# A change to a kernel

A Trainium2 kernel in raw Bass. Each change is traced through the code before it is run; then its result is given, and at the end why.

## The inputs

The reference program's inputs, by name, type and shape:

~~~text
x: float32 [16, 100, 512]
ctx_2048: float32 [16, 361, 512]
mask_BxS2_bk0: bool [16, 361]
g_xattn: float32 [1]
g_ffn: float32 [1]
L0_xattn_norm_w: float32 [512]
L0_xattn_wq: float32 [512, 512]
L0_xattn_wk: float32 [512, 512]
L0_xattn_wv: float32 [512, 512]
L0_xattn_wo: float32 [512, 512]
L0_xattn_wg: float32 [512, 512]
L0_ffn_gate_up_packed: int32 [2816, 64]
L0_ffn_gate_up_scales: float16 [4, 2816]
L0_ffn_down_packed: int32 [512, 176]
L0_ffn_down_scales: float16 [11, 512]
~~~

## The kernel

This version passes the check below. Parts that the changes do not touch are left out, as marked.

~~~python
from contextlib import ExitStack
import numpy as np
import concourse.bass as bass
from concourse import mybir
F32, F32R, BF16, F16 = mybir.dt.float32, mybir.dt.float32r, mybir.dt.bfloat16, mybir.dt.float16
I32, I16, U8 = mybir.dt.int32, mybir.dt.int16, mybir.dt.uint8
ALU = mybir.AluOpType
ACT = mybir.ActivationFunctionType
AXIS_X = mybir.AxisListType.X
B, L, D = 16, 100, 512
M = 361
HEADS, HD = 16, 32
KT = D // 128
NB = 4
GROUPS = B // NB
GT = NB * L
HG = 4
HPG = HEADS // HG
TAIL = 96
KC = NB * TAIL
CHUNK = 128
CHUNKS = KC // CHUNK
STEPS = HEADS
SEGMENTS = (((0, 96, 0), (96, 32, 1)), ((0, 64, 0), (64, 64, 1)), ((0, 32, 0), (32, 32, 1), (64, 64, 1)))
VW = HD + 2
# ... lines 26 to 43 left out
def build(nc, x, ctx_tail, ctx_full, mask, mask_tail, g_xattn, g_ffn, norm_w, wq, wk, wv, wo, wg,
          packed, gu_scales, dn_scales, identity, shifts, x1_dram, gu_dram, dn_dram, out):
    es = ExitStack()
    with es:
        def sem(name):
            return es.enter_context(nc.semaphore(name))
        def sb(stack, name, shape, dt):
            return stack.enter_context(nc.sbuf_tensor(name, shape, dt))
        ident = sb(es, "ident", [128, 128], F32)
# ... lines 53 to 57 left out
        tanhs = sb(es, "tanhs", [128, 2], F32)
        halfpow = sb(es, "halfpow", [128, 4], F32)
        coef_a = sb(es, "coef_a", [128, B], F32)
        tailsdo = sb(es, "tailsdo", [1, 1], I32)
        headmax = sb(es, "headmax", [1, 1], F32)
# ... lines 63 to 78 left out
        scale = sb(phase_a, "scale", [128, 2 * D], F16)
# ... lines 80 to 88 left out
        vb = [sb(phase_a, f"vb_{half}", [128, CHUNKS, 2, HEADS * VW], F32R) for half in ("hi", "lo")]
        mraw = sb(phase_a, "mraw", [128, KC], U8)
        mb = sb(phase_a, "mb", [128, KC], BF16)
        ones = sb(phase_a, "ones", [128, L], BF16)
# ... lines 93 to 97 left out
        flags = sb(phase_a, "flags", [B, 2], F32)
        flagdiag = sb(phase_a, "flagdiag", [B, 2, B], BF16)
        weight("wo")
        xa = sb(phase_a, "xa", [L, 2, D], F32)
        maskall = sb(setup_a, "maskall", [B, M], U8)
# ... lines 103 to 146 left out
        bank = [es.enter_context(nc.psum_tensor(f"bank{i}", [128, 512], F32)) for i in range(8)]
        SC, PT, PV = bank[2:6], bank[6], bank[7]
        FLAGS = bank[7]
        s_ident = sem("identity_loaded")
        s_shift, s_scales = sem("shifts_loaded"), sem("gate_up_scales_loaded")
        s_mask = sem("mask_loaded")
        s_normw = sem("norm_w_loaded")
        s_gates = sem("gate_scalars_loaded")
        s_w = {name: sem(f"{name}_loaded") for name in ("wq", "wk", "wv", "wg", "wo")}
        s_x = [sem(f"x_loaded{b}") for b in range(NB)]
        s_x1st = [sem(f"x1_stored{b}") for b in range(NB)]
        s_ctx, s_mraw = sem("ctx_loaded"), sem("tail_mask_loaded")
        s_whole = {name: sem(f"{name}_hi_done") for name in s_w}
        s_split = {name: sem(f"{name}_split") for name in s_w}
        s_setup = sem("dve_setup")
        s_tanh = sem("gates_tanh")
        s_flags = sem("flags_spread")
        s_pconst, s_vones = sem("pool_consts"), sem("value_blocks_set")
# ... lines 165 to 170 left out
        s_pj, s_pjhi, s_pjlo = sem("projected"), sem("projection_hi"), sem("projection_lo")
# ... lines 172 to 202 left out
        HI, LO = 0, 1
# ... lines 204 to 239 left out
        PASSES = ((HI, HI), (HI, LO), (LO, HI))
        def product(out_ap, lhs, rhs, tiles):
            last = None
            for t in range(tiles):
                for p, (a, b) in enumerate(PASSES):
# ... lines 245 to 251 stand in the diff
        LOOP_FROM, AHEAD, SCORES_AT = 6, 2, 2
        IN_STEPS = []
        for i in range(LOOP_FROM, LOOP_FROM + STEPS):
            IN_STEPS += ([f"S{(i // HPG + 1) % HG}"] if i % HPG == SCORES_AT else []) + BESIDE[i % STEPS]
        USERS = IN_STEPS[IN_STEPS.index("X0"):] + IN_STEPS[:IN_STEPS.index("X0")]
        OF_LAST = [n for n in USERS if n[0] in "GTO" and n not in IN_STEPS[:IN_STEPS.index("X0")] and n != "T0"]
        OF_LAST += [n for n in ("S2", "S3") if n not in IN_STEPS[:IN_STEPS.index("X0")]]
        CYCLE = [n for n in USERS if n[0] != "S"]
        SPLIT_JOBS = [n for n in CYCLE if n[0] in "XQKABT"]
# ... lines 261 to 266 left out
        FIRST_CYCLE = HEAD + [n for n in CYCLE if n not in OF_LAST and n not in HEAD]
        LAST_CYCLE = [n for n in CYCLE if n in OF_LAST]
        SPLIT_OF_LAST = sum(n[0] == "T" for n in OF_LAST)
        def order(c):
# ... lines 271 to 285 stand in the diff
            if isinstance(c, int) and c in (0, GROUPS):
                before = len(SPLIT_JOBS) * c - SPLIT_OF_LAST if c else 0
                return before + [n for n in order(c) if n in SPLIT_JOBS].index(name) + 1
            return len(SPLIT_JOBS) * c - SPLIT_OF_LAST + SPLIT_JOBS.index(name) + 1
        def owner(c, name):
            return c - 1 if name in OF_LAST else c
        def exists(c, name):
            return not isinstance(c, int) or (1 <= c if name in OF_LAST else 0 <= c < GROUPS)
        def before_in_bank(c, name, number):
            while True:
                at = users(c).index(name) if name else len(users(c))
# ... lines 297 to 300 left out
                if isinstance(c, int) and c < 0:
                    return None
        def beside(g, i):
            jobs = [(g + (i >= LOOP_FROM and IN_STEPS.index(n) >= IN_STEPS.index("X0")), n) for n in BESIDE[i]]
            return [job for job in jobs if exists(*job)]
        def step_ahead(g, i):
            g, i = (g, i + AHEAD) if i + AHEAD < STEPS else (g + 1, i + AHEAD - STEPS)
            return [(g, i)] if not isinstance(g, int) or g < GROUPS else []
        def scores_at(g, i):
            if i % HPG != SCORES_AT:
                return []
            g, hg = (g, i // HPG + 1) if i // HPG + 1 < HG else (g + 1, 0)
            return [(g, hg)] if not isinstance(g, int) or g < GROUPS else []
        def last_step(g, i):
            return (g, i - 1) if i else (g - 1, STEPS - 1)
        def value_cols(name, vh, rows, blk):
            c, half = int(name[1]), "AB".index(name[0])
            cols = slice(HPG * 2 * VW * half, HPG * 2 * VW * (half + 1))
            return vb[vh][rows, c, blk, cols].rearrange("p (h w) -> p h w", w=VW)[:, :, 0:HD]
        def tails_do(engine):
            engine.wait_ge(s_setup, SETUP)
            return engine.value_load(tailsdo[0:1, 0:1], min_val=0, max_val=1)
        FULL_JOBS = [f"V{c}" for c in range(CHUNKS)] + ["X"] + [f"{k}{hg}" for hg in range(HG) for k in "KQT"]
        def full_count(b, name):
            return len(FULL_JOBS) * b + FULL_JOBS.index(name) + 1
        SETUP = 8
        FJ, FO = bank[0], bank[1]
        @block.sync
# ... lines 329 to 347 stand in the diff
            sp.dma_start(shift[:, :], shifts).then_inc(s_shift, 16)
            sp.dma_start(scale16[:, :], gu_scales).then_inc(s_scales, 16)
            def load_residual(g, b):
                sp.dma_start(xa[:, b % 2, :], x[bass.ds(NB * g + b, 1)].rearrange("o t d -> (o t) d")).then_inc(s_xa[b % 2], 16)
            def load_tokens(g, b):
                sp.wait_ge(s_pj, split_count(g, f"X{b}"))
# ... lines 354 to 416 left out
            def full_loads(b):
                sp.dma_start(ctx_raw[:, :, 0:M], ctx_full[bass.ds(b, 1)].rearrange("o k p c -> p (o k) c")).then_inc(f_load, 16)
                sp.dma_start(xa[:, 0, :], x[bass.ds(b, 1)].rearrange("o t d -> (o t) d")).then_inc(f_load, 16)
                sp.dma_start(mraw[:, 0:M], mask[bass.ds(b, 1), :].broadcast_to([128, M])).then_inc(f_load, 16)
# ... lines 421 to 424 left out
            def cycle(g, last=False):
                for i in range(LOOP_FROM, LOOP_FROM + STEPS):
# ... lines 427 to 437 left out
                    elif i == CONTEXT_AT:
                        sp.wait_ge(s_pj, split_count(GROUPS - 1, "X3"))
# ... lines 440 to 463 left out
            with sp.If(tails_do(sp)):
# ... lines 465 to 474 left out
                sp.wait_ge(s_pj, split_count(GROUPS - 1, "B2"))
                load_gate_up(range(0, 4))
                sp.wait_ge(s_pj, split_count(GROUPS - 1, "Q3"))
                load_gate_up(range(4, 5))
                sp.wait_ge(s_pj, split_count(GROUPS - 1, "K3"))
# ... lines 480 to 499 left out
            with sp.Else():
                sp.wait_ge(s_pjlo, len(HEAD))
# ... lines 502 to 523 left out
        def _(pool):
            nc.gpsimd.memset(halfpow[:, :], -0.5).then_inc(s_pconst, 1)
            nc.gpsimd.memset(ones[:, :], 1.0).then_inc(s_pconst, 1)
            def mask_bias(g):
                wait_apart(pool, s_mraw, 16 * (g + 1))
                if not isinstance(g, int) or g:
                    wait_apart(pool, s_sc, STEPS * g)
                nc.gpsimd.tensor_scalar(mb[:, :], mraw[:, :], 1.0, MASKED, ALU.subtract, ALU.mult).then_inc(s_mb, 1)
            def ctx_lo(g, k):
                pool.wait_ge(s_ctxhi, KT * g + k + 1)
                nc.gpsimd.tensor_tensor(ctxT[LO][:, k, :], ctx_raw[:, k, :], ctxT[HI][:, k, :].bitcast(F32),
# ... lines 535 to 539 left out
            def step(g, i, last=False):
                if last and i == STATS_AT:
                    ffn_rstd(0)
                if not last:
                    for b in NORM_AT.get(i, ()):
                        layer_pow(g + 1, b)
                    for k in CTX_AT.get(i, ()):
                        ctx_lo(g + 1, k)
                    if i == MASK_AT:
                        mask_bias(g + 1)
            def weight_lo(name, k):
                pool.wait_ge(s_whole[name], k + 1)
# ... lines 552 to 561 stand in the diff
                                 1.0).then_inc(s_vones, 1)
            wait_apart(pool, s_vones, VALUES_SET)
# ... lines 564 to 572 stand in the diff
            def hidden_lo(j, t):
                n = FT * j + t
                pool.wait_ge(s_hhi, n + 1)
                cols = ring(TG * j, TG)
                nc.gpsimd.tensor_tensor(hT[t][LO][:, cols], hidden[n % 2][:, :], hT[t][HI][:, cols].bitcast(F32), ALU.subtract)\
                  .then_inc(s_hlo, 1)
            def gate_sum(j, t):
# ... lines 580 to 582 left out
                nc.gpsimd.tensor_tensor(a[:, :], a[:, :], b[:, :], ALU.add).then_inc(s_gate_sum, 1)
            def up_sum(j, t):
# ... lines 585 to 587 left out
                nc.gpsimd.tensor_tensor(a[:, :], a[:, :], b[:, :], ALU.add).then_inc(s_up_sum, 1)
# ... lines 589 to 627 left out
            with pool.Else():
# ... lines 629 to 631 left out
                pool.wait_ge(f_pow, B)
# ... lines 633 to 638 left out
        def _(act):
            def weight_hi(name, k):
                if k == 0:
                    act.wait_ge(s_w[name], 16)
                src = raw[name][:, k, :]
                if name in ("wq", "wg"):
                    nc.scalar.activation(W[name][HI][:, k, :], src, ACT.Copy, scale=normw[:, k:k + 1]).then_inc(s_whole[name], 1)
                else:
                    nc.scalar.activation(W[name][HI][:, k, :], src, ACT.Copy).then_inc(s_whole[name], 1)
            def ctx_hi(g, k):
                if k == 0:
                    act.wait_ge(s_ctx, 16 * (g + 1))
                    if not isinstance(g, int) or g:
                        act.wait_ge(s_pj, split_count(g - 1, "K3"))
                nc.scalar.activation(ctxT[HI][:, k, :], ctx_raw[:, k, :], ACT.Copy).then_inc(s_ctxhi, 1)
            def job_hi(c, name):
                n = int(name[1])
                src = job_bank(c, name)
                if name[0] == "G":
                    act.wait_ge(s_g, NB * owner(c, name) + n + 1)
                    if not isinstance(owner(c, name), int) or owner(c, name):
                        act.wait_ge(s_x1st[n], 16 * owner(c, name) + 16)
                    nc.scalar.activation(gate[n][:, :], src[0:L, :], ACT.Tanh, scale=0.5).then_inc(s_gate, 1)
                    return
                act.wait_ge(s_pj, split_count(c, name))
                if name[0] in "AB":
                    for first, count, blk in SEGMENTS[n]:
                        rows = slice(first, first + count)
                        last = nc.scalar.activation(value_cols(name, HI, rows, blk),
                                                    src[rows, 0:HALF].rearrange("p (h d) -> p h d", d=HD), ACT.Copy)
                elif name[0] == "X":
                    last = nc.scalar.activation(xT[HI][:, :, L * n:L * n + L],
                                                src[:, 0:KT * L].rearrange("p (k t) -> p k t", k=KT), ACT.Copy)
                elif name[0] == "Q":
                    last = nc.scalar.activation(qT[HI][:, :], src[:, 0:GT], ACT.Copy, scale=HD ** -0.5)
                elif name[0] == "K":
                    last = nc.scalar.activation(kT[HI][:, :], src[:, 0:KC], ACT.Copy)
                else:
                    last = nc.scalar.activation(oT[HI][:, n, :], src[:, 0:GT], ACT.Copy)
                last.then_inc(s_pjhi, 1)
            def exp_step(g, i):
                n = STEPS * g + i
                act.wait_ge(s_max, n + 1)
                if not isinstance(n, int) or n >= 2:
                    act.wait_ge(s_pt, n - 1)
                for b in range(NB):
                    cols = slice(TAIL * b, TAIL * b + TAIL)
                    last = nc.scalar.activation(probs[i % 2][:, cols], SC[i % HPG][0:L, cols], ACT.Exp, bias=nmax[:, i % 4, b:b + 1])
                last.then_inc(s_exp, 1)
            def probsT_hi(g, i):
# ... lines 689 to 692 left out
                nc.scalar.activation(pT[i % 2][HI][:, :, :].rearrange("k c t -> k (c t)"), PT[:, 0:CHUNKS * L],
                                     ACT.Copy).then_inc(s_pthi, 1)
            def step(g, i, last=False):
                probsT_hi(g, i)
                for ahead in step_ahead(g, i):
                    exp_step(*ahead)
                for job in beside(g, i):
                    if job[1][0] != "O":
                        job_hi(*job)
# ... lines 702 to 708 left out
                        act.wait_ge(s_unit, 1)
                    ffn_tile(0, FIRST_AT[i])
                if not last:
                    for k in CTX_AT.get(i, ()):
# ... lines 713 to 718 stand in the diff
                if k >= 2:
                    job_hi(0, f"X{k - 2}")
            for k in range(KT):
                if k < 2:
                    job_hi(0, f"X{k + 2}")
                ctx_hi(0, k)
            for k in range(KT):
                weight_hi("wk", k)
            for k in range(KT):
# ... lines 728 to 737 stand in the diff
                nc.scalar.activation(mT[j % 2][HI][:, :, 128 * m:128 * m + rows],
                                     turned(j, m)[:, 0:KT * rows].rearrange("p (k t) -> p k t", k=KT), ACT.Copy).then_inc(s_mthi, 1)
            def full_hi(b, name):
                act.wait_ge(f_pj, full_count(b, name))
                n = int(name[1:] or 0)
                if name[0] == "V":
                    last = nc.scalar.activation(vb[HI][:, n, 0, :].rearrange("p (h w) -> p h w", w=VW)[:, :, 0:HD],
                                                FJ[:, :].rearrange("p (h d) -> p h d", d=HD), ACT.Copy)
                elif name[0] == "X":
                    last = nc.scalar.activation(xT[HI][:, :, 0:L], FJ[:, 0:KT * L].rearrange("p (k t) -> p k t", k=KT), ACT.Copy)
                elif name[0] == "Q":
                    last = nc.scalar.activation(qT[HI][:, 0:L], FJ[:, 0:L], ACT.Copy, scale=HD ** -0.5)
                elif name[0] == "K":
                    last = nc.scalar.activation(kT[HI][:, :], FJ[:, 0:KC], ACT.Copy)
                else:
                    last = nc.scalar.activation(oT[HI][:, n, 0:L], FJ[:, 0:L], ACT.Copy)
                last.then_inc(f_pjhi, 1)
            def scale_product(j, t, i, k):
# ... lines 756 to 759 left out
                nc.scalar.activation(part[n % 2][i][k][:, :], product_bank(j, t, i, k)[:, 0:TG], ACT.Copy,
                                     scale=scale32[:, t, i, k:k + 1]).then_inc(s_ea, 1)
            def tanh_gate(j, t):
                n = FT * j + t
                act.wait_ge(s_gate_sum, n + 1)
                nc.scalar.activation(tgate[n % 2][:, :], part[n % 2][0][0][:, :], ACT.Tanh, scale=0.5).then_inc(s_tg, 1)
            def hidden_hi(j, t):
# ... lines 767 to 770 left out
                nc.scalar.activation(hT[t][HI][:, ring(TG * j, TG)], hidden[n % 2][:, :], ACT.Copy).then_inc(s_hhi, 1)
# ... lines 772 to 792 left out
            def rest():
# ... lines 794 to 796 left out
                        ffn_tile(j, t)
                for n in tiles_done(FGROUPS, 0):
                    square(n)
                hidden_hi(FGROUPS - 1, FT - 1)
# ... lines 801 to 814 stand in the diff
                    for i in range(LOOP_FROM):
                        step(g + 1, i)
                for i in range(LOOP_FROM, STEPS):
                    step(GROUPS - 1, i, True)
                for part_of in AT_LAST:
                    if part_of == "T3":
                        job_hi(GROUPS, "T3")
                    elif isinstance(part_of, int):
# ... lines 823 to 830 stand in the diff
                    for k in range(KT):
                        last = nc.scalar.activation(ctxT[HI][:, k, 0:M], ctx_raw[:, k, 0:M], ACT.Copy)
                    last.then_inc(f_ctxhi, 1)
                    for name in FULL_JOBS[0:CHUNKS + 1]:
                        full_hi(b, name)
                    for hg in range(HG):
                        full_hi(b, f"K{hg}")
                        full_hi(b, f"Q{hg}")
                        for h in range(HPG):
                            n = HEADS * b + HPG * hg + h
                            act.wait_ge(f_max, n + 1)
                            nc.scalar.activation(probs[0][:, :], SC[h][0:L, 0:KC], ACT.Exp, bias=nmax[:, h, 0:1]).then_inc(f_exp, 1)
                            act.wait_ge(f_pt, n + 1)
                            nc.scalar.activation(pT[0][HI][:, :, :].rearrange("k c t -> k (c t)"), PT[:, 0:CHUNKS * L], ACT.Copy)\
                              .then_inc(f_pthi, 1)
                        full_hi(b, f"T{hg}")
                    act.wait_ge(f_g, b + 1)
                    nc.scalar.activation(gate[0][:, :], FJ[0:L, :], ACT.Tanh, scale=0.5).then_inc(f_gate, 1)
                act.wait_ge(f_gate, B)
# ... lines 850 to 857 left out
        def _(dve):
            nc.vector.memset(mv[:, :, :], 0.0).then_inc(s_setup, 1)
            def weight_lo(name, k):
                dve.wait_ge(s_whole[name], k + 1)
                lo, hi = W[name][LO][:, k, :], W[name][HI][:, k, :].bitcast(F32)
                if name in ("wq", "wg"):
                    last = nc.vector.scalar_tensor_tensor(lo, raw[name][:, k, :], normw[:, k:k + 1], hi, ALU.mult, ALU.subtract)
                else:
                    last = nc.vector.tensor_tensor(lo, raw[name][:, k, :], hi, ALU.subtract)
                last.then_inc(s_split[name], 1)
            def job_lo(c, name):
                n = int(name[1])
                dve.wait_ge(s_pjhi, split_count(c, name))
                src = job_bank(c, name)
                if name[0] in "AB":
                    for first, count, blk in SEGMENTS[n]:
                        rows = slice(first, first + count)
                        last = nc.vector.tensor_tensor(value_cols(name, LO, rows, blk), src[rows, 0:HALF].rearrange("p (h d) -> p h d", d=HD),
                                                       value_cols(name, HI, rows, blk).bitcast(F32), ALU.subtract)
                elif name[0] == "X":
                    last = nc.vector.tensor_tensor(xT[LO][:, :, L * n:L * n + L], src[:, 0:KT * L].rearrange("p (k t) -> p k t", k=KT),
                                                   xT[HI][:, :, L * n:L * n + L].bitcast(F32), ALU.subtract)
                elif name[0] == "Q":
                    last = nc.vector.scalar_tensor_tensor(qT[LO][:, :], src[:, 0:GT], HD ** -0.5, qT[HI][:, :].bitcast(F32),
                                                          ALU.mult, ALU.subtract)
                elif name[0] == "K":
                    last = nc.vector.tensor_tensor(kT[LO][:, :], src[:, 0:KC], kT[HI][:, :].bitcast(F32), ALU.subtract)
                else:
                    last = nc.vector.tensor_tensor(oT[LO][:, n, :], src[:, 0:GT], oT[HI][:, n, :].bitcast(F32), ALU.subtract)
                last.then_inc(s_pjlo, 1)
# ... lines 888 to 900 left out
            def row_max(g, i):
                dve.wait_ge(s_sc, STEPS * g + i + 1)
                nc.vector.tensor_reduce(nmax[:, i % 4, :], SC[i % HPG][0:L, 0:KC].rearrange("t (b k) -> t b k", b=NB),
                                        AXIS_X, ALU.max, negate=True).then_inc(s_max, 1)
# ... lines 905 to 909 left out
            def attn_norm(g, i):
                n, hg, h = STEPS * g + i, i // HPG, i % HPG
# ... lines 912 to 915 left out
                nc.vector.tensor_tensor(o[hg % 2][:, :, HD * h:HD * h + HD], pv[:, :, 0:HD],
                                        rinv[:, i % 4, :].unsqueeze(2).broadcast_to([L, NB, HD]), ALU.mult).then_inc(s_on, 1)
            def output(g, b):
# ... lines 919 to 921 left out
                nc.vector.scalar_tensor_tensor(gate[b][:, :], gate[b][:, :], 1.0, job_bank(g + 1, f"O{b}")[0:L, :],
                                               ALU.add, ALU.mult).then_inc(s_gated, 1)
                dve.wait_ge(s_gated, n + 1)
                dve.wait_ge(s_xa[b % 2], 32 * g + 16 * (b // 2 + 1))
                nc.vector.scalar_tensor_tensor(gate[b][:, :], gate[b][:, :], coef_a[0:L, bass.ds(n, 1)], xa[:, b % 2, :],
                                               ALU.mult, ALU.add).then_inc(s_x1, 1)
            def step(g, i, last=False, cycle=None):
# ... lines 929 to 939 left out
                if not last:
                    for b in NORM_AT.get(i, ()):
# ... lines 942 to 945 left out
                for c, name in beside(g, i):
                    if name[0] == "O":
                        output(c - 1, int(name[1]))
                    elif name[0] != "G":
                        job_lo(c, name)
                if not last:
                    for b in NORM_AT.get(i - 1, ()):
# ... lines 953 to 955 left out
                    if i == min(NORMED_AT):
                        dve.wait_ge(s_ctxlo, KT * GROUPS)
                    ffn_normalise(0, NORMED_AT[i])
                if last and i in TURNED_AT:
# ... lines 960 to 969 stand in the diff
                    job_lo(0, f"X{k - 2}")
            for b in (2, 3):
                job_lo(0, f"X{b}")
# ... lines 973 to 993 stand in the diff
                word, code = words[q % 2], fp4[:, :]
                down = KINDS[q] == "d"
                if stage == 0:
                    dve.wait_ge(s_words[q % 2], 16 * (len(KINDS) // 2 * g + q // 2 + 1))
                    nc.vector.tensor_scalar(word[:, :], word[:, :], shift[:, 0:1], None, ALU.logical_shift_left).then_inc(s_shifted, 1)
                    if down:
                        dve.wait_ge(s_dscale, 16 * (d + 1))
                        nc.vector.tensor_scalar(scale_a[:, :].bitcast(I16), scale[:, :].bitcast(I16), -2, None,
                                                ALU.bitwise_and).then_inc(s_scale, 1)
                elif stage == 1:
# ... lines 1004 to 1006 left out
                    if down:
                        dve.wait_ge(s_scale, d + 1)
                        nc.vector.tensor_tensor(scale[:, :], scale[:, :], scale_a[:, :], ALU.subtract).then_inc(s_scaleb, 1)
# ... lines 1010 to 1012 left out
                elif stage == 3:
# ... lines 1014 to 1016 left out
                    if down:
                        nc.vector.tensor_tensor(left[m % 2][:, :], code.bitcast(F16), scale_a[:, :], ALU.mult).then_inc(s_left, 1)
                    else:
                        nc.vector.tensor_copy(left[m % 2][:, :], code.bitcast(F16)).then_inc(s_left, 1)
                elif down:
# ... lines 1022 to 1024 left out
                    nc.vector.tensor_tensor(left[m % 2][:, :], code.bitcast(F16), scale[:, :], ALU.mult).then_inc(s_left, 1)
            def scales_cast():
                dve.wait_ge(s_shift, 16)
                dve.wait_ge(s_scales, 16)
                nc.vector.tensor_scalar(scale32[:, :, :, :].rearrange("p t i k -> p (t i k)"), scale16[:, :], FP4_UNIT, None,
                                        ALU.mult).then_inc(s_unit, 1)
            def ffn_stats(j, m):
# ... lines 1032 to 1043 left out
                nc.vector.tensor_scalar(var[:, 0:3], mv[:, 0:3, 1], LN_EPS, None, ALU.add).then_inc(s_bln, 1)
# ... lines 1045 to 1077 left out
            def scale_add(j, t, i, k):
# ... lines 1079 to 1082 left out
                nc.vector.scalar_tensor_tensor(onto, product_bank(j, t, i, k)[:, 0:TG], scale32[:, t, i, k:k + 1], onto,
                                               ALU.mult, ALU.add).then_inc(s_ed, 1)
# ... lines 1085 to 1091 left out
            def times_up(j, t):
# ... lines 1093 to 1095 left out
                nc.vector.tensor_tensor(hidden[n % 2][:, :], hidden[n % 2][:, :], part[n % 2][1][0][:, :], ALU.mult).then_inc(s_h, 1)
            def mean_square(n):
                slot, rows = n % 2, OTILES[n]
                dve.wait_ge(s_sq, n + 1)
                nc.vector.tensor_scalar(ms[0:rows, slot:slot + 1], ssq[0:rows, slot:slot + 1], 1.0 / D, RMS_EPS * (2 / FP4_UNIT) ** 2,
                                        ALU.mult, ALU.add).then_inc(s_ms, 1)
            def output_tile(n):
                slot, rows = n % 2, OTILES[n]
                dve.wait_ge(s_rr, n + 1)
                nc.vector.tensor_scalar(coef_y[0:rows, slot:slot + 1], rrms[0:rows, slot:slot + 1], tanhs[0:rows, 1:2], None,
                                        ALU.mult).then_inc(s_cy, 1)
                dve.wait_ge(s_cy, n + 1)
                dve.wait_ge(s_xr[slot], 16 * (n // 2 + 1))
                nc.vector.scalar_tensor_tensor(yo[slot][0:rows, :], bank[6 + slot][0:rows, :], coef_y[0:rows, slot:slot + 1],
                                               xr[slot][0:rows, :], ALU.mult, ALU.add).then_inc(s_yo, 1)
# ... lines 1111 to 1130 left out
            def rest():
# ... lines 1132 to 1136 left out
                times_up(FGROUPS - 1, FT - 1)
                for n in tiles_done(FGROUPS, 0):
                    output_tile(n)
                for n in TILES_BESIDE[FGROUPS]:
# ... lines 1141 to 1153 stand in the diff
                        step(g, i, cycle=g)
                    for i in range(LOOP_FROM):
                        step(g + 1, i, cycle=g)
                for i in range(LOOP_FROM, STEPS):
                    step(GROUPS - 1, i, True)
                for part_of in AT_LAST:
                    if part_of == "H":
                        attn_norm(GROUPS - 1, STEPS - 1)
                    elif part_of == "T3":
                        job_lo(GROUPS, "T3")
                    elif isinstance(part_of, int):
                        ffn_tile(0, part_of)
                    else:
# ... lines 1167 to 1173 stand in the diff
                for half in range(2):
                    nc.vector.memset(ctxT[half][:, :, M:KC].bitcast(F32), 0.0).then_inc(f_ctx, 1)
                for c in range(CHUNKS):
                    nc.vector.memset(vb[HI][:, c, 0, :].rearrange("p (h w) -> p h w", w=VW)[:, :, HD:HD + 1].bitcast(F32), 1.0)\
                      .then_inc(f_ctx, 1)
                nc.vector.memset(mb[:, M:KC], -MASKED).then_inc(f_bias, 1)
                with dve.Fori(0, B) as b:
                    dve.wait_ge(f_load, 48 * b + 48)
                    nc.vector.tensor_scalar(mb[:, 0:M], mraw[:, 0:M], 1.0, MASKED, ALU.subtract, ALU.mult).then_inc(f_bias, 1)
# ... lines 1183 to 1186 left out
                    nc.vector.tensor_scalar(var[0:L, 0:1], mv[0:L, 0, 1:2], 1.0 + RMS_EPS, LN_EPS * RMS_EPS, ALU.mult, ALU.add)\
                      .then_inc(f_ln, 1)
                    dve.wait_ge(f_pow, b + 1)
                    nc.vector.tensor_scalar(xn[:, 0, :], xa[:, 0, :], mv[0:L, 0, 0:1], rstd[0:L, 0:1], ALU.subtract, ALU.mult)\
# ... lines 1191 to 1198 left out
                    for hg in range(HG):
                        full_lo(b, f"K{hg}")
                        full_lo(b, f"Q{hg}")
                        for h in range(HPG):
                            n = HEADS * b + HPG * hg + h
                            dve.wait_ge(f_sc, n + 1)
                            nc.vector.tensor_reduce(nmax[:, h, 0:1], SC[h][0:L, 0:KC], AXIS_X, ALU.max, negate=True).then_inc(f_max, 1)
# ... lines 1206 to 1220 left out
                    nc.vector.scalar_tensor_tensor(xa[:, 0, :], gate[1][:, :], coef_a[0:L, bass.ds(b, 1)], xa[:, 0, :],
                                                   ALU.mult, ALU.add).then_inc(f_x1, 1)
# ... lines 1223 to 1239 left out
        def _(pe):
            def open_bank(c, name, number):
# ... lines 1242 to 1252 left out
                else:
                    pe.wait_ge(s_pjlo, split_count(c, other))
            def job(c, name):
                n = int(name[1])
                dst = job_bank(c, name)
                open_bank(c, name, bank_of(c, name))
                if name[0] in "AB":
                    cols = slice(HALF * "AB".index(name[0]), HALF * "AB".index(name[0]) + HALF)
                    last = product(dst[:, 0:HALF], lambda a, k: ctxT[a][:, k, CHUNK * n:CHUNK * n + CHUNK],
                                   lambda a, k: W["wv"][a][:, k, cols], KT)
                elif name[0] == "K":
                    if n == 0:
                        pe.wait_ge(s_ctxlo, KT * (c + 1))
                    last = product(dst[:, 0:KC], lambda a, k: W["wk"][a][:, k, 128 * n:128 * n + 128],
                                   lambda a, k: ctxT[a][:, k, :], KT)
                elif name[0] == "X":
                    pe.wait_ge(s_xn, NB * c + n + 1)
                    for k in range(KT):
                        last = nc.tensor.transpose(dst[:, L * k:L * k + L], xn[:, n, 128 * k:128 * k + 128], ident[0:L, 0:L])
                elif name[0] == "Q":
                    if n == 0:
                        pe.wait_ge(s_pjlo, split_count(c, "X3"))
                    last = product(dst[:, 0:GT], lambda a, k: W["wq"][a][:, k, 128 * n:128 * n + 128],
                                   lambda a, k: xT[a][:, k, :], KT)
                elif name[0] == "T":
                    pe.wait_ge(s_on, STEPS * owner(c, name) + HPG * n + HPG)
                    for b in range(NB):
                        last = nc.tensor.transpose(dst[:, L * b:L * b + L], o[n % 2][:, b, :], ident[0:L, 0:L])
                elif name[0] == "G":
                    last = product(dst[0:L, :], lambda a, k: xT[a][:, k, L * n:L * n + L], lambda a, k: W["wg"][a][:, k, :], KT)
                    last.then_inc(s_g, 1)
                    return
                else:
                    pe.wait_ge(s_pjlo, split_count(c, "T3"))
                    last = product(dst[0:L, :], lambda a, k: oT[a][:, k, L * n:L * n + L], lambda a, k: W["wo"][a][:, k, :], KT)
                    last.then_inc(s_o, 1)
                    return
                last.then_inc(s_pj, 1)
            def scores(g, hg):
                n = STEPS * g + HPG * hg
                pe.wait_ge(s_pjlo, split_count(g, max(f"K{hg}", f"Q{hg}", key=CYCLE.index)))
                if hg == 0:
                    pe.wait_ge(s_mb, g + 1)
                for h in range(HPG):
                    open_bank(g + 1 if f"S{hg}" in OF_LAST else g, f"S{hg}", 2 + h)
                    nc.tensor.matmul(SC[h][0:L, 0:KC], ones[HD * h:HD * h + 1, :], mb[HD * h:HD * h + 1, :], start=True, stop=False)
                for b in range(NB):
                    keys = slice(TAIL * b, TAIL * b + TAIL)
# ... lines 1301 to 1308 left out
            def transpose_probs(g, i):
                n = STEPS * g + i
                pe.wait_ge(s_exp, n + 1)
                if not isinstance(n, int) or n:
                    pe.wait_ge(s_ptlo, n)
                for c in range(CHUNKS):
                    last = nc.tensor.transpose(PT[:, L * c:L * c + L], probs[i % 2][:, CHUNK * c:CHUNK * c + CHUNK], ident[0:L, 0:L])
                last.then_inc(s_pt, 1)
            def attend(g, i):
                n = STEPS * g + i
                pe.wait_ge(s_ptlo, n + 1)
                if i in (0, STEPS // 2):
                    pe.wait_ge(s_pjlo, split_count(g, "B2" if i else "A2"))
                if not isinstance(n, int) or n:
                    pe.wait_ge(s_on, n)
                for c in (0, 2, 1):
                    for p, (ph, vh) in enumerate(PASSES):
                        last = nc.tensor.matmul(PV[0:L, VW * c:VW * c + 2 * VW].rearrange("t (b w) -> t b w", w=VW), pT[i % 2][ph][:, c, :],
                                                vb[vh][:, c, :, VW * i:VW * i + VW], start=c == 0 and p == 0, stop=c == 1 and p == 2)
                last.then_inc(s_pv, 1)
            def step(g, i, last=False):
                transpose_probs(g, i)
                if not isinstance(g, int) or g or i:
# ... lines 1332 to 1334 left out
                if isinstance(g, int) and (g, i) == (0, 5):
                    pe.wait_ge(s_split["wg"], KT)
                for c, name in beside(g, i):
                    job(c, name)
                if last and i in TURNED_AT:
                    if i == min(TURNED_AT):
                        pe.wait_ge(s_gate, NB * (GROUPS - 1) + 2)
# ... lines 1342 to 1347 stand in the diff
            pe.wait_ge(s_split["wq"], KT)
# ... lines 1349 to 1360 stand in the diff
                if j == 2 and m == 0:
                    pe.wait_ge(s_mtlo, 6)
                elif j != 1 and (j or m):
                    pe.wait_ge(s_mtlo, 3 * j + m)
                for k in range(KT):
                    last = nc.tensor.transpose(turned(j, m)[:, rows * k:rows * k + rows],
                                               mn[m][0:rows, 128 * k:128 * k + 128], ident[0:rows, 0:rows])
# ... lines 1368 to 1381 left out
            def full_job(b, name):
                n = int(name[1:] or 0)
                if name == FULL_JOBS[0]:
                    pe.wait_ge(f_ctx, b + 3 + CHUNKS)
# ... lines 1386 to 1439 left out
            def rest():
                for j in range(1, FGROUPS):
                    for t in range(FT):
                        ffn_tile(j, t)
                for n in TILES_BESIDE[FGROUPS]:
                    for c in range(FT):
# ... lines 1446 to 1451 stand in the diff
                for i in range(LOOP_FROM):
                    step(0, i)
                pe.wait_ge(s_split["wo"], KT)
                with pe.Fori(0, GROUPS - 1) as g:
# ... lines 1456 to 1461 left out
                for part_of in AT_LAST:
                    if part_of == "H":
                        attend(GROUPS - 1, STEPS - 1)
                    elif isinstance(part_of, int):
                        ffn_tile(0, part_of, True)
                    else:
# ... lines 1468 to 1474 stand in the diff
                    for name in FULL_JOBS[0:CHUNKS + 1]:
                        full_job(b, name)
                    pe.wait_ge(f_bias, b + 2)
                    for hg in range(HG):
                        full_job(b, f"K{hg}")
                        full_job(b, f"Q{hg}")
                        pe.wait_ge(f_pjlo, full_count(b, f"Q{hg}"))
                        for h in range(HPG):
                            rows = slice(HD * h, HD * h + HD)
                            nc.tensor.matmul(SC[h][0:L, 0:KC], ones[HD * h:HD * h + 1, :], mb[HD * h:HD * h + 1, :], start=True, stop=False)
                            for p, (qh, kh) in enumerate(PASSES):
                                last = nc.tensor.matmul(SC[h][0:L, 0:KC], qT[qh][rows, 0:L], kT[kh][rows, :], start=False, stop=p == 2)
                            last.then_inc(f_sc, 1)
                        for h in range(HPG):
                            n, head = HEADS * b + HPG * hg + h, HPG * hg + h
                            pe.wait_ge(f_exp, n + 1)
                            for c in range(CHUNKS):
                                last = nc.tensor.transpose(PT[:, L * c:L * c + L], probs[0][:, CHUNK * c:CHUNK * c + CHUNK], ident[0:L, 0:L])
# ... lines 1493 to 1503 left out
                    product(FJ[0:L, :], lambda a, k: xT[a][:, k, 0:L], lambda a, k: W["wg"][a][:, k, :], KT).then_inc(f_g, 1)
                    product(FO[0:L, :], lambda a, k: oT[a][:, k, 0:L], lambda a, k: W["wo"][a][:, k, :], KT).then_inc(f_o, 1)
# ... lines 1506 to 1563 left out
~~~

## The check

Each version is built for the chip and then run in the instruction-level simulator with its race detector on. The run must end, and the outputs must be finite and agree with the reference within bounds. A version can fail by a data race, a semaphore race, a deadlock, NaN or inf, wrong values, a read of memory that it has not written, or a refusal by the build. The simulator fills memory that was never written with NaN and refuses most reads of bytes that still belong to an earlier tile.

## Change 1, to the kernel above

~~~diff
--- before.py
+++ after.py
@@ -245,7 +245,7 @@
                     last = nc.tensor.matmul(out_ap, lhs(a, t), rhs(b, t), start=t == 0 and p == 0,
                                             stop=t == tiles - 1 and p == 2)
             return last
-        HEAD = ["X0", "X1", "X2", "X3", "Q0", "K0", "A0"]
+        HEAD = ["X0", "X1", "X2", "X3", "Q0", "K0"]
         BESIDE = {0: ["Q1", "B0"], 1: ["K1", "T3", "B1"], 2: ["O0"], 3: ["O1", "B2"], 4: ["Q2", "O2"], 5: ["O3", "K2", "T0"],
                   6: ["G0"], 7: ["Q3", "G1"], 8: ["K3", "X0"], 9: ["T1", "G2", "X1"], 10: ["G3", "X2"], 11: ["X3", "K0"],
                   12: ["Q0"], 13: ["T2", "A0"], 14: ["A1"], 15: ["A2"]}
@@ -271,15 +271,16 @@
             return {0: FIRST_CYCLE, GROUPS: LAST_CYCLE}.get(c, CYCLE) if isinstance(c, int) else CYCLE
         BANK_OF = dict(G0=0, Q3=2, G1=1, K3=0, X0=3, T1=2, G2=1, X1=0, G3=1, X2=0, X3=2, K0=1, Q0=0, T2=2, A0=1, A1=0, A2=2,
                        Q1=1, B0=3, K1=0, T3=2, B1=3, O0=1, O1=0, B2=2, Q2=1, O2=0, O3=1, K2=0, T0=1)
+        BANK_OF_FIRST = {**BANK_OF, **dict(X0=3, X1=0, X2=4, X3=2, A0=0, A1=1, A2=0)}
         BANK_OF_LAST = {**BANK_OF, **dict(G2=0, G3=0, T2=1, T3=1, O0=1, O1=5, O2=1, O3=5)}
         def users(c):
             if not isinstance(c, int) or 0 < c < GROUPS:
                 return USERS
             if c == GROUPS:
                 return [n for n in USERS if n in OF_LAST]
-            return HEAD + [n for n in USERS if n not in OF_LAST and n not in HEAD]
+            return HEAD + ["S0"] + [n for n in USERS if n not in OF_LAST and n not in HEAD and n != "S0"]
         def bank_of(c, name):
-            return (BANK_OF_LAST if isinstance(c, int) and c == GROUPS else BANK_OF)[name]
+            return ({0: BANK_OF_FIRST, GROUPS: BANK_OF_LAST}.get(c, BANK_OF) if isinstance(c, int) else BANK_OF)[name]
         def job_bank(c, name):
             return bank[bank_of(c, name)]
         def split_count(c, name):
@@ -329,19 +330,19 @@
         def _(sp):
             sp.dma_start(gates[:, 0:1], g_xattn.unsqueeze(0).broadcast_to([128, 1])).then_inc(s_gates, 16)
             sp.dma_start(gates[:, 1:2], g_ffn.unsqueeze(0).broadcast_to([128, 1])).then_inc(s_gates, 16)
+            sp.dma_start(maskall[:, :], mask).then_inc(s_mask, 16)
             for b in range(NB):
                 sp.dma_start(xn[:, b, :], x[b]).then_inc(s_x[b], 16)
+            sp.dma_start(ident[:, :], identity).then_inc(s_ident, 16)
             sp.dma_start(normw[:, :], norm_w).then_inc(s_normw, 16)
             def load_weight(name, w):
                 sp.dma_start(raw[name][:, :, :], w.rearrange("(k p) n -> p k n", p=128)).then_inc(s_w[name], 16)
             def load_tail_mask(g):
                 sp.dma_start(mraw[:, :], mask_tail[bass.ds(g, 1), :].broadcast_to([128, KC])).then_inc(s_mraw, 16)
             load_weight("wq", wq)
-            sp.dma_start(ident[:, :], identity).then_inc(s_ident, 16)
             sp.dma_start(ctx_raw[:, :, :], ctx_tail[0]).then_inc(s_ctx, 16)
+            sp.dma_start(mraw[:, :], mask_tail[0:1, :].broadcast_to([128, KC])).then_inc(s_mraw, 16)
             load_weight("wk", wk)
-            sp.dma_start(maskall[:, :], mask).then_inc(s_mask, 16)
-            sp.dma_start(mraw[:, :], mask_tail[0:1, :].broadcast_to([128, KC])).then_inc(s_mraw, 16)
             load_weight("wv", wv)
             load_weight("wg", wg)
             load_weight("wo", wo)
@@ -552,10 +553,10 @@
                 nc.gpsimd.tensor_tensor(W[name][LO][:, k, :], raw[name][:, k, :], W[name][HI][:, k, :].bitcast(F32), ALU.subtract)\
                   .then_inc(s_split[name], 1)
             nc.gpsimd.memset(vb[HI][:, :, :, :].bitcast(F32), 0.0).then_inc(s_vones, 1)
+            nc.gpsimd.memset(vb[LO][:, :, :, :].bitcast(F32), 0.0).then_inc(s_vones, 1)
             pool.wait_ge(s_pconst, 2)
             for b in range(NB):
                 layer_pow(0, b)
-            nc.gpsimd.memset(vb[LO][:, :, :, :].bitcast(F32), 0.0).then_inc(s_vones, 1)
             for n, (c, first, count, blk) in enumerate((c, *seg) for c in range(CHUNKS) for seg in SEGMENTS[c]):
                 wait_apart(pool, s_vones, n + 2)
                 nc.gpsimd.memset(vb[HI][first:first + count, c, blk, :].rearrange("p (h w) -> p h w", w=VW)[:, :, HD:HD + 1].bitcast(F32),
@@ -564,9 +565,10 @@
             for k in range(KT):
                 ctx_lo(0, k)
             mask_bias(0)
-            for name in ("wv", "wo"):
-                for k in range(KT):
-                    weight_lo(name, k)
+            for k in (0, 1):
+                weight_lo("wv", k)
+            for k in range(KT):
+                weight_lo("wo", k)
             def ffn_rstd(j):
                 pool.wait_ge(s_bln, 3 * j + 3)
                 nc.gpsimd.tensor_tensor(rstd[:, 0:3], var[:, 0:3], halfpow[:, 0:3], ALU.pow).then_inc(s_bpow, 1)
@@ -713,6 +715,10 @@
                         ctx_hi(g + 1, k)
             act.wait_ge(s_gates, 32)
             nc.scalar.activation(tanhs[:, :], gates[:, :], ACT.Tanh).then_inc(s_tanh, 1)
+            act.wait_ge(s_setup, 3)
+            act.wait_ge(s_ident, 16)
+            for f in range(2):
+                nc.scalar.activation(flagdiag[:, f, :], ident[0:B, 0:B], ACT.Copy, scale=flags[:, f:f + 1]).then_inc(s_setup, 1)
             act.wait_ge(s_normw, 16)
             for k in range(KT):
                 weight_hi("wq", k)
@@ -728,10 +734,6 @@
                 weight_hi("wv", k)
             job_hi(0, "Q0")
             job_hi(0, "K0")
-            for k in range(KT):
-                weight_hi("wg", k)
-            for k in range(KT):
-                weight_hi("wo", k)
             def mT_hi(j, m):
                 act.wait_ge(s_mt, 3 * j + m + 1)
                 rows = ROWS[m]
@@ -801,14 +803,16 @@
                 for n in TILES_BESIDE[FGROUPS]:
                     square(n)
             with act.If(tails_do(act)):
+                exp_step(0, 0)
                 act.wait_ge(s_vones, 2)
                 job_hi(0, "A0")
-                for i in range(AHEAD):
-                    exp_step(0, i)
+                exp_step(0, 1)
                 job_hi(0, "A1")
                 job_hi(0, "A2")
                 for i in range(LOOP_FROM):
                     step(0, i)
+                    for name in ("wg", "wo") if i < KT else ():
+                        weight_hi(name, i)
                 with act.Fori(0, GROUPS - 1) as g:
                     for i in range(LOOP_FROM, STEPS):
                         step(g, i)
@@ -823,8 +827,10 @@
                         ffn_tile(0, part_of)
                 rest()
             with act.Else():
+                for name in ("wg", "wo"):
+                    for k in range(KT):
+                        weight_hi(name, k)
                 act.wait_ge(s_vones, 2)
-                job_hi(0, "A0")
                 act.wait_ge(s_pjlo, len(HEAD))
                 with act.Fori(0, B) as b:
                     act.wait_ge(f_load, 48 * b + 48)
@@ -960,10 +966,19 @@
                     mT_lo(0, TURNED_AT[i])
                 if last and i in FIRST_AT:
                     ffn_tile(0, FIRST_AT[i])
+            dve.wait_ge(s_mask, 16)
+            nc.vector.tensor_reduce(flags[:, 0:1], maskall[:, :], AXIS_X, ALU.max).then_inc(s_setup, 1)
+            nc.vector.tensor_reduce(flags[:, 1:2], maskall[:, 0:M - TAIL], AXIS_X, ALU.max).then_inc(s_setup, 1)
             for b in range(NB):
                 layer_stats(0, b)
             for b in range(NB):
                 normalise(0, b)
+            dve.wait_ge(s_flags, 1)
+            nc.vector.tensor_reduce(headmax[:, :], FLAGS[0:1, B:2 * B], AXIS_X, ALU.max).then_inc(s_setup, 1)
+            dve.wait_ge(s_setup, 6)
+            nc.vector.tensor_scalar(tailsdo[:, :], headmax[:, :], -1.0, 1.0, ALU.mult, ALU.add).then_inc(s_setup, 1)
+            dve.wait_ge(s_tanh, 1)
+            nc.vector.tensor_scalar(coef_a[0:L, :], FLAGS[0:L, 0:B], tanhs[0:L, 0:1], 0.5, ALU.mult, ALU.mult).then_inc(s_setup, 1)
             for k in range(KT):
                 weight_lo("wq", k)
                 if k >= 2:
@@ -973,21 +988,9 @@
             for k in range(KT):
                 weight_lo("wk", k)
             job_lo(0, "Q0")
-            dve.wait_ge(s_mask, 16)
-            nc.vector.tensor_reduce(flags[:, 0:1], maskall[:, :], AXIS_X, ALU.max).then_inc(s_setup, 1)
-            nc.vector.tensor_reduce(flags[:, 1:2], maskall[:, 0:M - TAIL], AXIS_X, ALU.max).then_inc(s_setup, 1)
-            dve.wait_ge(s_setup, 3)
-            for f in range(2):
-                nc.vector.tensor_scalar(flagdiag[:, f, :], ident[0:B, 0:B], flags[:, f:f + 1], None, ALU.mult).then_inc(s_setup, 1)
+            for k in (2, 3):
+                weight_lo("wv", k)
             job_lo(0, "K0")
-            dve.wait_ge(s_flags, 1)
-            nc.vector.tensor_reduce(headmax[:, :], FLAGS[0:1, B:2 * B], AXIS_X, ALU.max).then_inc(s_setup, 1)
-            dve.wait_ge(s_setup, 6)
-            nc.vector.tensor_scalar(tailsdo[:, :], headmax[:, :], -1.0, 1.0, ALU.mult, ALU.add).then_inc(s_setup, 1)
-            dve.wait_ge(s_tanh, 1)
-            nc.vector.tensor_scalar(coef_a[0:L, :], FLAGS[0:L, 0:B], tanhs[0:L, 0:1], 0.5, ALU.mult, ALU.mult).then_inc(s_setup, 1)
-            for k in range(KT):
-                weight_lo("wg", k)
             SIGN, MAGNITUDE = 0x80008000 - (1 << 32), 0x0E000E00
             def decode(g, q, stage):
                 n, d = len(KINDS) * g + q, KINDS.count("d") * g + KINDS[:q].count("d")
@@ -1141,13 +1144,14 @@
                     mean_square(n)
                     output_tile(n)
             with dve.If(tails_do(dve)):
-                job_lo(0, "A0")
                 for i in range(AHEAD):
                     row_max(0, i)
-                job_lo(0, "A1")
-                job_lo(0, "A2")
+                for c in range(CHUNKS):
+                    job_lo(0, f"A{c}")
                 for i in range(LOOP_FROM):
                     step(0, i)
+                    if i < KT:
+                        weight_lo("wg", i)
                 scales_cast()
                 with dve.Fori(0, GROUPS - 1) as g:
                     for i in range(LOOP_FROM, STEPS):
@@ -1167,7 +1171,8 @@
                         output(GROUPS - 1, int(part_of[1]))
                 rest()
             with dve.Else():
-                job_lo(0, "A0")
+                for k in range(KT):
+                    weight_lo("wg", k)
                 dve.wait_ge(s_pjlo, len(HEAD))
                 dve.wait_ge(s_vones, VALUES_SET)
                 dve.wait_ge(s_mb, 1)
@@ -1342,6 +1347,10 @@
                     transpose_tile(0, TURNED_AT[i])
                 if last and i in FIRST_AT:
                     ffn_tile(0, FIRST_AT[i], True)
+            pe.wait_ge(s_pconst, 2)
+            pe.wait_ge(s_setup, 5)
+            nc.tensor.matmul(FLAGS[0:L, 0:2 * B], ones[0:B, :], flagdiag[:, :, :].rearrange("p f b -> p (f b)"), start=True, stop=True)\
+              .then_inc(s_flags, 1)
             pe.wait_ge(s_ident, 16)
             for b in range(NB):
                 job(0, f"X{b}")
@@ -1349,12 +1358,6 @@
             job(0, "Q0")
             pe.wait_ge(s_split["wk"], KT)
             job(0, "K0")
-            pe.wait_ge(s_pconst, 2)
-            pe.wait_ge(s_setup, 5)
-            nc.tensor.matmul(FLAGS[0:L, 0:2 * B], ones[0:B, :], flagdiag[:, :, :].rearrange("p f b -> p (f b)"), start=True, stop=True)\
-              .then_inc(s_flags, 1)
-            pe.wait_ge(s_split["wv"], KT)
-            job(0, "A0")
             def transpose_tile(j, m):
                 rows = ROWS[m]
                 wait_apart(pe, s_mn, 3 * j + m + 1)
@@ -1446,6 +1449,8 @@
                         down(n, c)
             with pe.If(tails_do(pe)):
                 scores(0, 0)
+                pe.wait_ge(s_split["wv"], KT)
+                job(0, "A0")
                 job(0, "A1")
                 pe.wait_ge(s_vones, VALUES_SET)
                 job(0, "A2")
@@ -1468,7 +1473,7 @@
                         job(GROUPS, part_of)
                 rest()
             with pe.Else():
-                for name in ("wg", "wo"):
+                for name in ("wv", "wg", "wo"):
                     pe.wait_ge(s_split[name], KT)
                 pe.wait_ge(s_pjlo, len(HEAD))
                 with pe.Fori(0, B) as b:
~~~

### Trace

1. The hunks, in order.
 - `HEAD` loses A0, so it is six jobs.
 - `BANK_OF_FIRST` gives cycle 0 its own banks: X0=3, X1=0, X2=4, X3=2, A0=0, A1=1, A2=0. Q0=0 and K0=1 stay.
 - `users(0)` puts S0 straight after `HEAD`.
 - Sync loads `maskall`, `ident` and `mraw` in a new order.
 - Pool clears `vb[LO]` earlier. It splits only k=0,1 of wv, then wo.
 - ACT makes `flagdiag`. wg and wo hi move into steps 0 to 3, or into Else. `exp_step(0, 0)` goes before A0.
 - DVE computes flags, `headmax`, `tailsdo` and `coef_a` early, splits wv k=2,3, and does wg in the steps or in Else. A0 lo follows the first row maxima.
 - PE does the FLAGS matmul (bank 7) first. `scores(0, 0)` now precedes A0, and the wv wait moves.

2. Expansion of the lists. `IN_STEPS` from i=6: S2 G0, Q3 G1, K3 X0, T1 G2 X1, S3 G3 X2, X3 K0, Q0, T2 A0, S0 A1, A2, Q1 B0, K1 T3 B1, S1 O0, O1 B2, Q2 O2, O3 K2 T0. `USERS` starts at X0. `OF_LAST` is T1 G2 G3 T2 T3 O0 to O3 and S3; S0 is not in it. `CYCLE` has K0 before Q0, since step 11 is `["X3", "K0"]` and step 12 is `["Q0"]`.
 `FIRST_CYCLE` begins X0 X1 X2 X3 Q0 K0 A0 A1 A2, so `split_count(0, ...)` gives X0..X3 = 1..4, Q0 = 5, K0 = 6, A0 = 7, A1 = 8, A2 = 9.
 Jobs on PE run X0..X3, Q0, K0, then A0, A1, A2. ACT and DVE evacuate in the same order, so the counts agree.

3. `s_setup` with two incrementers. DVE: `mv` memset 1, two reduces 2 and 3. ACT waits for 3 and adds 4 and 5. PE waits for 5 and increments `s_flags`. DVE waits for that, and adds 6, 7, 8. Can another increment meet the wait for 3 or 5? DVE's sixth is behind `dve.wait_ge(s_flags, 1)`, so none can.

4. FLAGS bank and operands. PE writes bank 7 after `s_pconst` reaches 2 (so `ones` is set) and after both `flagdiag` writes. `coef_a` and `headmax` read bank 7 on DVE. `attend` reuses the bank only behind `tails_do`, which waits for `SETUP` = 8, that is for `coef_a`. `flagdiag` on ACT takes `ident` after `act.wait_ge(s_ident, 16)`, and a `[B, 1]` scale pointer, which ScalarE accepts. Closed.

5. Do PE, ACT and DVE circle in the prologue? FLAGS on PE needs the mask reduces and ACT's copies, which need `ident` and `s_setup` 3 only. `tanhs` is first on ACT. DVE's wait on `s_flags` comes after `normalise`, whose results PE needs only for X0 to X3. No cycle in the visible lines.

6. wv is split by two engines: Pool does k=0,1 and DVE k=2,3, on different rows of `W["wv"][LO]`. PE waits for the full `KT` = 4 before A0, so which engine counts first is immaterial. ACT does all wv hi before Q0, so `s_whole` serves both.

7. `scores(0, 0)` is the large move. Its wait is:
 `pe.wait_ge(s_pjlo, split_count(g, max(f"K{hg}", f"Q{hg}", key=CYCLE.index)))`.
 With g=0 and hg=0, `max` by `CYCLE.index` chooses Q0, because K0 precedes Q0 in `CYCLE`. The count is `split_count(0, "Q0")` = 5. In the first cycle K0 is the later one, at 6. So this wait is met once Q0's low part is written, and says nothing of K0.

8. Does some other wait before the score matmuls cover K0? PE instructions after `job(0, "K0")` are now `tails_do(pe)` and `scores(0, 0)`.
 - `tails_do` waits for `s_setup` 8. The eighth increment is `coef_a`, which on DVE comes before wq's split, X0 and K0. Not covered.
 - `pe.wait_ge(s_mb, g + 1)`: `mask_bias(0)` on Pool follows `ctx_lo(0, k)` and waits for `s_mraw`. Pool waits for nothing of K0. Not covered.
 - `open_bank` for S0, banks 2 to 5: by `users(0)`, bank 2 was last X3 (4), bank 3 X0 (1), bank 4 X2 (3), bank 5 none. All counts are at most 4. Not covered.
 
9. How was K0 covered before? Then `job(0, "A0")` stood on PE between K0 and the scores. A0 was in bank 1, K0's bank, so `open_bank` waited through `pe.wait_ge(s_pjlo, split_count(c, other))` for K0. That wait leaves with the move: A0 now comes after the scores. A1, in bank 1, makes the equivalent wait later still.

10. The accesses. `job_hi(0, "K0")` on ACT writes `kT[HI]`, after `s_pj` reaches 6. `job_lo(0, "K0")` on DVE writes `kT[LO]` after `s_pjhi` 6, and behind `weight_lo("wv", k)` for k=2,3. The score matmuls read `kT`; their exact lines (1301 to 1308) are left out, but K0 is produced for them, the printed wait names it, and the printed full path multiplies `qT` by `kT[kh]`. PE order does not help, since K0's matmul only fills bank 1; the copy into SBUF belongs to other engines. As the Trainium skill's architecture overview says, engines run in parallel and synchronise only through semaphores. So writes of `kT` by ACT and DVE are unordered with PE's read. Nothing printed closes it.

11. Timing. When `s_pjlo` reaches 5, DVE still has two wv splits and K0 to do. The `s_mb` wait may delay PE, since Pool's clears of `vb` are large, so the values might even come out right. The missing order remains on every schedule. If PE really arrives early, `kT` is unwritten and NaN would be read, were the read let through.

12. Remaining places. A0 in bank 0 waits for Q0 and A2 for A0; both are in `users(0)` order. `exp_step(0, 0)` before A0 needs `s_max` 1 from `row_max(0, 0)`, which needs only the scores. wg and wo hi in steps 0 to 3: PE needs wg at `(0, 5)` and wo after step 5, both later. Pool stalls on wo until ACT's step 3. Whether DVE's early steps need Pool depends on `NORM_AT`, left out. Else: ACT, DVE and PE wait for `len(HEAD)` = 6, which K0's low part meets.

13. Weighing. The likeliest fault is the first `scores(0, 0)` reading `kT` with only Q0's count awaited; the race detector should meet it on any schedule. An unwritten read is the same fault under a particular timing. A Pool stall is only possible. The forecast is a data race on `kT`.

Verdict before the run: it fails with a data race (chance of passing: 7 in 100).

### Result

The version read memory that it had not written, or went out of bounds.

~~~text
RuntimeError: Attempt to read data for sbuf tensor kT_hi (id: 46) accessed memory that's uninitialized
~~~

## Trying a fix

Step 7 found it: `scores(0, 0)` waits for `s_pjlo` 5, Q0's count, while K0's is 6. `kT_hi`, the tensor in the message, is `kT[HI]`, which only `job_hi(0, "K0")` has to fill by then. The wait must follow the order of its own cycle.

~~~diff
--- before.py
+++ after.py
@@ -1296,5 +1296,5 @@
             def scores(g, hg):
                 n = STEPS * g + HPG * hg
-                pe.wait_ge(s_pjlo, split_count(g, max(f"K{hg}", f"Q{hg}", key=CYCLE.index)))
+                pe.wait_ge(s_pjlo, split_count(g, max(f"K{hg}", f"Q{hg}", key=order(g).index)))
                 if hg == 0:
                     pe.wait_ge(s_mb, g + 1)
~~~

For g=0, `order(g)` is `FIRST_CYCLE`, so the wait becomes 6, after both halves of K0. Later groups keep `CYCLE` and their counts. K0's low part needs only work issued before the scores, so no new circle appears. The remaining risk is a second fault that the early stop hid, such as Pool held at wo until ACT's step 3, or a bank or buffer wait in a left-out line. That risk is moderate. Chance of passing: 86 in 100.

The patched version passed the check.

The pass confirms that counting by the order of cycle 0 cures the fault: the wait becomes 6, and neither a second fault nor a circle showed in the simulator; the patched version was not run on a chip. Every move of the change is kept. The longer wait adds the order that the reads of `kT` need. The score matmuls (lines 1301 to 1308) and part of `open_bank` are left out, so that these matmuls are the reader rests on the message, the printed wait and the passing patch, and how the old bank wait was formed is read from the lines that are printed. No other printed wait picks its job by `CYCLE.index`.

## Why change 1 failed

The rule that decides the case, from the Trainium skill's architecture overview, is that engines synchronise only through semaphores: a count does not order a reader behind the jobs counted after it, in the order of that cycle. The line of the wait also stood in the passing kernel. There A0, in K0's bank 1, ran on PE before the scores, so opening its bank waited for K0. A chip would be exposed to stale `kT` too (not run).

The trace in hindsight. The cause was reached in steps 7 to 10; the weak part is step 13, which ranked "a data race on `kT`" first, resting on step 11.

Step 11 said that the `s_mb` wait may delay PE, "since Pool's clears of `vb` are large". That was not checked against PE's K0 job, which has `pe.wait_ge(s_ctxlo, KT * (c + 1))`. Pool issues the `vb` clears before `ctx_lo(0, k)`, and the K0 product already waits for all four `ctx_lo` results. After them only `mask_bias(0)`, one `tensor_scalar` behind the load of `mraw`, remains for `s_mb`, and twelve K0 matmuls run meanwhile. PE therefore likely arrives soon after its product, when ACT may only begin the copy into `kT[HI]`.

This is also the first use of `kT`, so early arrival finds unwritten bytes. Step 11 itself said "`kT` is unwritten and NaN would be read", yet step 13 set this below the race. Step 13 also held that the race detector "should meet it on any schedule"; on this schedule the run ended at the unwritten read, and no race was reported. The DVE work that step 11 cited delays `kT[LO]`, while the message names the high half.

Step 12's possible Pool stall on wo is no fault shown: the patched version keeps those lines and ended.

To carry over. When a change moves a job that came between a producer and its reader, check what the waits of the moved job covered, and recompute the reader's count-based waits in the order of the cycle in which it runs. If the uncovered read is the buffer's first use, and the reader's own preceding waits leave little to delay it, expect an unwritten read rather than a reported race.
